# A change to a kernel

A Trainium2 kernel in Tile. Each change is traced through the code before it is run; then its result is given, and at the end why.

## The inputs

From the reference program:

~~~python
kernel_name = 'mk_decoder_postln_d4_seqx_r8_9a095b'
~~~

The reference program's inputs, by name, type and shape:

~~~text
x: float32 [16, 128, 128]
ctx_1024: float32 [16, 128, 128]
mask_BxSxS2_ik1: int32 [16, 128, 128]
mask_BxS2_if1: int32 [16, 128]
L0_attn_W_ih: float32 [80, 128]
L0_attn_W_hh: float32 [80, 20]
L0_attn_b_ih: float32 [80]
L0_attn_b_hh: float32 [80]
L0_attn_W_mu: float32 [3, 20]
L0_attn_b_mu: float32 [3]
L0_attn_W_sig: float32 [1, 20]
L0_attn_b_sig: float32 [1]
L0_xattn_Wq: float32 [128, 128]
L0_xattn_bq: float32 [128]
L0_xattn_Wk: float32 [128, 128]
L0_xattn_bk: float32 [128]
L0_xattn_Wv: float32 [128, 128]
L0_xattn_bv: float32 [128]
L0_xattn_Wo: float32 [128, 128]
L0_xattn_bo: float32 [128]
L0_ffn_g_info: float32 [12, 2, 128]
L0_ffn_W_qkv: float32 [128, 384]
L0_ffn_W_proj: float32 [128, 128]
L0_ffn_b_proj: float32 [128]
L1_attn_Wqkv: float32 [384, 128]
L1_attn_bqkv: float32 [384]
L1_attn_Wout: float32 [128, 128]
L1_attn_bout: float32 [128]
L1_attn_gamma: float32 [128]
L1_attn_beta: float32 [128]
L1_xattn_Wq: float32 [128, 128]
L1_xattn_bq: float32 [128]
L1_xattn_Wk: float32 [128, 128]
L1_xattn_bk: float32 [128]
L1_xattn_Wv: float32 [128, 128]
L1_xattn_bv: float32 [128]
L1_ffn_ln1_g: float32 [128]
L1_ffn_ln1_b: float32 [128]
L1_ffn_w1: float32 [512, 128]
L1_ffn_b1: float32 [512]
L1_ffn_ln2_g: float32 [512]
L1_ffn_ln2_b: float32 [512]
L1_ffn_w2: float32 [128, 512]
L1_ffn_b2: float32 [128]
L2_attn_q_w1: float32 [128, 512]
L2_attn_q_b1: float32 [512]
L2_attn_q_w2: float32 [512, 128]
L2_attn_q_b2: float32 [128]
L2_attn_k_w1: float32 [128, 512]
L2_attn_k_b1: float32 [512]
L2_attn_k_w2: float32 [512, 128]
L2_attn_k_b2: float32 [128]
L2_attn_v_w1: float32 [128, 512]
L2_attn_v_b1: float32 [512]
L2_attn_v_w2: float32 [512, 128]
L2_attn_v_b2: float32 [128]
L2_attn_proj_w: float32 [128, 128]
L2_attn_proj_b: float32 [128]
L2_xattn_Wq: float32 [128, 128]
L2_xattn_bq: float32 [128]
L2_xattn_Wk: float32 [128, 128]
L2_xattn_bk: float32 [128]
L2_xattn_Wv: float32 [128, 128]
L2_xattn_bv: float32 [128]
L2_xattn_Wo: float32 [128, 128]
L2_xattn_bo: float32 [128]
L2_ffn_ln1_g: float32 [128]
L2_ffn_ln1_b: float32 [128]
L2_ffn_w1: float32 [512, 128]
L2_ffn_b1: float32 [512]
L2_ffn_ln2_g: float32 [512]
L2_ffn_ln2_b: float32 [512]
L2_ffn_w2: float32 [128, 512]
L2_ffn_b2: float32 [128]
L3_attn_Wq: float32 [128, 128]
L3_attn_bq: float32 [128]
L3_attn_Wk: float32 [128, 8]
L3_attn_bk: float32 [8]
L3_attn_Wv: float32 [128, 8]
L3_attn_bv: float32 [8]
L3_attn_Wo: float32 [128, 128]
L3_attn_bo: float32 [128]
L3_xattn_ln_m_g: float32 [128]
L3_xattn_ln_m_b: float32 [128]
L3_xattn_ln_l_g: float32 [128]
L3_xattn_ln_l_b: float32 [128]
L3_xattn_Wq: float32 [128, 1024]
L3_xattn_Wkv: float32 [128, 2048]
L3_xattn_Wout: float32 [1024, 128]
L3_ffn_Wg: float32 [8, 128]
L3_ffn_W1: float32 [8, 512, 128]
L3_ffn_b1: float32 [8, 512]
L3_ffn_Wo: float32 [128, 256]
L3_ffn_bo: float32 [128]
~~~

## The kernel

This version passes the check below. Parts that the changes do not touch are left out, as marked.

~~~python
import numpy as _np
import concourse.bass as bass
import concourse.tile as tile
from concourse import mybir
from contextlib import ExitStack
F32 = mybir.dt.float32
F32R = mybir.dt.float32r
BF16 = mybir.dt.bfloat16
I32 = mybir.dt.int32
AF = mybir.ActivationFunctionType
ALU = mybir.AluOpType
AX = mybir.AxisListType
PSUM = bass.MemoryType.PSUM
DRAM = bass.MemoryType.DRAM
B, S, D, H, DK = 16, 128, 128, 16, 8
NG, GB = 4, 4
NT = GB * S
EPS = 1e-5
N2, N3, N4, N8 = 4, 2, 2, 2
NR, NV, NZ = 11, 3, 3
RING = {"M": "01", "E": "23", "ME": "0213"}
SKEW = 3.0
NORM_S = tuple(range(12))
H_S = (8,)
G2_P = 1
Q_S = 0
Y_S = ()
MAXY = 5.0
BOTH = (3,)
SKEW2 = 6.0
BIG = 1e30
MAGIC = 12582912.0
_PERM = _np.array([(2 * hp + j) * DK + d for j in range(2) for d in range(DK) for hp in range(8)])
def _blocks(w):
    k, n = w.shape
    return w.reshape(k // 128, 128, n).transpose(1, 0, 2).reshape(128, -1)
_ROT = _np.array([2, 3, 0, 1])
def layout(i):
    W = {}
    c = _np.ascontiguousarray
    W["l0a"] = c(i["L0_attn_W_ih"].T)
    W["l0x"] = _np.concatenate([i["L0_xattn_Wq"].T[:, _PERM], i["L0_xattn_Wk"].T[:, _PERM],
                                i["L0_xattn_Wv"].T, i["L0_xattn_Wo"].T], 1)
    q = i["L0_ffn_W_qkv"]
    W["l0f"] = _np.concatenate([q[:, :128][:, _PERM], q[:, 128:256][:, _PERM], q[:, 256:], i["L0_ffn_W_proj"]], 1)
    q = i["L1_attn_Wqkv"].T
    W["l1a"] = _np.concatenate([q[:, :128][:, _PERM], q[:, 128:256][:, _PERM], q[:, 256:], i["L1_attn_Wout"].T], 1)
    W["l1x"] = _np.concatenate([i["L1_xattn_Wq"], i["L1_xattn_Wk"], i["L1_xattn_Wv"]], 1)
    W["l1f"] = _np.concatenate([i["L1_ffn_w1"].T, _blocks(i["L1_ffn_w2"].T)], 1)
    W["l2a1"] = _np.concatenate([i["L2_attn_q_w1"], i["L2_attn_k_w1"], i["L2_attn_v_w1"]], 1)
    W["l2a2"] = _np.concatenate([_blocks(i["L2_attn_q_w2"][:, _PERM]), _blocks(i["L2_attn_k_w2"][:, _PERM]),
                                 _blocks(i["L2_attn_v_w2"]), i["L2_attn_proj_w"]], 1)
    W["l2x"] = _np.concatenate([i["L2_xattn_Wq"].T[:, _PERM], i["L2_xattn_Wk"].T[:, _PERM],
                                i["L2_xattn_Wv"].T, i["L2_xattn_Wo"].T], 1)
    W["l2f"] = _np.concatenate([i["L2_ffn_w1"].T, _blocks(i["L2_ffn_w2"].T)], 1)
    dk = _PERM % DK
    rot = _np.where(dk < 4, (_PERM - dk) + _ROT[dk % 4], _PERM)
    rk = _np.where(dk < 4, _ROT[dk % 4], dk)
    W["l3a"] = _np.concatenate([i["L3_attn_Wq"][:, _PERM], i["L3_attn_Wq"][:, rot],
                                i["L3_attn_Wk"][:, dk], i["L3_attn_Wk"][:, rk],
                                _np.tile(i["L3_attn_Wv"], (1, H)), i["L3_attn_Wo"]], 1)
    W["l3xq"] = _blocks(i["L3_xattn_Wq"].T)
    W["l3xk"] = _blocks(i["L3_xattn_Wkv"][:, :1024].T)
    W["l3xv"] = i["L3_xattn_Wkv"][:, 1024:]
    W["l3xo"] = _blocks(i["L3_xattn_Wout"])
    W["l3f1"] = i["L3_ffn_W1"].reshape(8 * 512, 128).T
    W["l3fo"] = _np.concatenate([_blocks(i["L3_ffn_Wo"].T), i["L3_ffn_Wg"].T], 1)
    cols = [("l0x_bq", i["L0_xattn_bq"][_PERM]), ("l0x_bk", i["L0_xattn_bk"][_PERM]),
            ("l0x_bv", i["L0_xattn_bv"]),
            ("l1a_bq", i["L1_attn_bqkv"][:128][_PERM]), ("l1a_bk", i["L1_attn_bqkv"][128:256][_PERM]),
            ("l1x_bq", i["L1_xattn_bq"]), ("l1x_bk", i["L1_xattn_bk"]),
            ("l1f_g1", i["L1_ffn_ln1_g"]), ("l1f_b1", i["L1_ffn_ln1_b"]),
            ("l2a_q2", i["L2_attn_q_b2"][_PERM]), ("l2a_k2", i["L2_attn_k_b2"][_PERM]), ("l2a_v2", i["L2_attn_v_b2"]),
            ("l2x_bq", i["L2_xattn_bq"][_PERM]), ("l2x_bk", i["L2_xattn_bk"][_PERM]), ("l2x_bv", i["L2_xattn_bv"]),
            ("l3a_bq", i["L3_attn_bq"][_PERM]), ("l3a_bqr", i["L3_attn_bq"][rot]),
            ("l3a_bk", i["L3_attn_bk"][dk]), ("l3a_bkr", i["L3_attn_bk"][rk]), ("l3a_bv", _np.tile(i["L3_attn_bv"], H)),
# ... lines 77 to 99 left out
    W = {k: c(v) for k, v in W.items()}
# ... lines 101 to 105 left out
    C = _np.ones((128, S), f)
# ... lines 107 to 121 left out
    K = {"id": _np.eye(128, dtype=f),
         "rel": (t[None] / (t[:, None] + f(1))).astype(f),
         "tril": _np.tril(_np.ones((128, 128), f)),
         "triu": _np.triu(_np.ones((128, 128), f)),
         "cos": C, "sin": Sn, "head": head,
         "ones": _np.ones((128, 16), f),
         "m5": (t[:, None] >= 5).astype(f)}
    kc, o = {}, 0
    for n, v in K.items():
        kc[n] = (o, v.shape[1])
        o += v.shape[1]
    W["konst"] = c(_np.concatenate(list(K.values()), 1))
    W["k80"] = c(_np.concatenate([hd, selq], 1))
    W["k16"] = c(_np.tile(((t + 1) / f(128))[None], (16, 1)).astype(f))
    sel = _np.zeros((8, 8, 128), f)
    for e in range(8):
        sel[e, e] = 1
    W["sel8"] = c(sel.reshape(8, 1024))
    meta = {"cols": {n: k for k, (n, _) in enumerate(cols)}, "konst": kc}
    ro, o = {}, 0
    for n, v in rows:
        ro[n] = (o, v.size)
        o += v.size
    meta["rows"] = ro
    return W, meta
class Decoder:
    def __init__(self, ctx, tc, ap, meta):
        self.ctx, self.tc, self.nc, self.ap, self.meta = ctx, tc, tc.nc, ap, meta
        nc = self.nc
        P = lambda n, bufs=1, **k: ctx.enter_context(tc.tile_pool(name=n, bufs=bufs, **k))
        self.cp = P("const")
        self.xp = P("x", 6)
        self.wk = P("work", 2)
        self.sm = P("small", 4)
        self.dp = P("dram", 2, space=DRAM)
        self.ps = P("ps", 8, space=PSUM)
        self.rr = 0
        self.set = 0
        self.done = {}
        self.held = {}
        self.ks = {}
        self.nring = {}
        self.layer = {}
        self.values = False
        self.nvp = 0
        self.rot = 0
        cp = self.cp
        kt = cp.tile([128, ap["konst"].shape[1]], F32, name="kt")
        nc.sync.dma_start(kt[:, :128], ap["konst"][:, :128])
        self.k = {n: kt[:, o:o + w] for n, (o, w) in meta["konst"].items()}
        self.ident = self.k["id"]
        self.xs = []
        for g in range(NG):
            x = self.xp.tile([128, GB, D], F32, name="x", tag=f"x{g}", bufs=1)
            nc.sync.dma_start(x, ap["x"][g * GB:(g + 1) * GB].rearrange("b t d -> t b d"))
            self.xs.append(x)
        self.kt = kt
        self.cols = cp.tile([128, ap["cols"].shape[1]], F32, name="cols")
        self.scol = {}
        self._rows = {}
    def constants(self):
        nc, cp, ap = self.nc, self.cp, self.ap
        nc.sync.dma_start(self.kt[:, 128:], ap["konst"][:, 128:])
        nc.sync.dma_start(self.cols, ap["cols"])
        self.identb = cp.tile([128, 128], BF16, name="identb")
        nc.vector.tensor_copy(self.identb, self.ident)
        self.half = cp.tile([128, 16], F32, name="half")
        nc.vector.memset(self.half, -0.5)
        self.nmagic = cp.tile([128, 1], F32, name="nmagic")
        nc.vector.memset(self.nmagic, -MAGIC)
        self.onesf = cp.tile([128, 128], F32, name="onesf")
        nc.vector.memset(self.onesf, 1.0)
        self.onesb = cp.tile([1, 128], BF16, name="onesb")
        nc.vector.memset(self.onesb, 1.0)
        dram = lambda n, sh, dt=BF16: self.dp.tile(sh, dt, name=n, bufs=1)
        self.dram = dram
        self.Dq = [dram(f"Dq{n}", [8, 128, NT]) for n in range(NG)]
        self.Dk = [dram(f"Dk{n}", [8, 128, NT]) for n in range(NG)]
        self.Dk7 = [dram(f"Dl{n}", [8, 128, NT]) for n in range(NG)]
        self.kz = [cp.tile([128, 8, 2, S], BF16, name=f"kz{n}") for n in range(NZ)]
        self.nkz = 0
        for kz in self.kz:
            for j in range(2):
                nc.vector.memset(kz[64 * j:64 * j + 64, :, 1 - j, :], 0.0)
        self.vp = [cp.tile([128, H, 32], F32, name=f"vp{n}") for n in range(NV)]
        for vp in self.vp:
            nc.gpsimd.memset(vp, 0.0)
            for h in range(2):
                nc.gpsimd.memset(vp.rearrange("p (t i) c -> p t i c", i=2)[:, :, h, 16 + h:17 + h], 1.0)
    def T2(self, shape, name, dt=F32):
        return self.wk.tile(shape, dt, name=name, tag=f"T2_{self.set}", bufs=N2)
    def T3(self, shape, name, dt=F32):
        return self.wk.tile(shape, dt, name=name, tag=f"T3_{self.set}", bufs=N3)
    def T4(self, shape, name, dt=F32):
        return self.wk.tile(shape, dt, name=name, tag=f"T4_{self.set}", bufs=N4)
    def T8(self, shape, name, dt=F32):
        return self.wk.tile(shape, dt, name=name, tag=f"T8_{self.set}", bufs=N8)
    def S(self, shape, name, dt=F32, bufs=1):
        return self.sm.tile(shape, dt, name=name, tag=f"{name}_{self.set}", bufs=bufs)
    def bank(self, name="bk", dt=F32, which=None):
        h = self.held.get(self.set)
        if which is None:
            which = "o"
            if h:
                self.rot += 1
                which = "o" if self.rot % (len(RING[h]) + 1) == 0 else h
        tag = f"own{self.set}"
        if which != "o":
            r = RING.get(which) or which
            n = self.nring[which] = self.nring.get(which, 0) + 1
            tag = "ring" + r[n % len(r)]
        return self.ps.tile([128, 512 if dt == F32 else 1024], dt, name=name, tag=tag, bufs=1)
    def acquire(self, which="ME"):
        assert self.set not in self.held
        while True:
            for w in which:
                if w not in self.held.values():
                    self.held[self.set] = w
                    return w
            yield 0.5
    def release(self):
        del self.held[self.set]
    def row(self, n):
        if n not in self._rows:
            o, w = self.meta["rows"][n]
            t = self.cp.tile([128, w], F32, name="r_" + n, tag="R1", bufs=NR)
            self.nc.sync.dma_start(t, self.ap["rows"][:, o:o + w].to_broadcast([128, w]))
            self._rows[n] = t
        return self._rows[n]
    def wide_row(self, n):
        o, w = self.meta["rows"][n]
        t = self.T2([128, w], "r_" + n)
        self.nc.sync.dma_start(t, self.ap["rows"][:, o:o + w].to_broadcast([128, w]))
        return t
    def col(self, n, p=128):
        c = self.meta["cols"][n]
        return self.cols[:p, c:c + 1]
    def scaled_col(self, n, s):
        if n not in self.scol:
            t = self.cp.tile([128, 1], F32, name="sc_" + n)
            self.nc.vector.tensor_scalar(t, self.col(n), s, None, ALU.mult)
            self.scol[n] = t
        return self.scol[n]
    def load(self, src, shape, name, T, dt=F32):
        t = T(shape, name, F32 if dt == F32R else dt)
        self.nc.sync.dma_start(t, src)
        return t.bitcast(F32R) if dt == F32R else t
    def wait(self, n):
        while n not in self.done:
            yield 0.25
        return self.done[n]
    def evac(self, out, in_, eng=None):
        if eng is None:
            self.rr += 1
            eng = "sv"[self.rr % 2]
        if eng == "s":
            self.nc.scalar.copy(out, in_)
        else:
            self.nc.vector.tensor_copy(out, in_)
    def pmul(self, out, in_, s):
        self.nc.gpsimd.tensor_scalar(out, in_, s, 0.0, ALU.mult, ALU.add)
    def psub(self, out, a, b):
        self.nc.gpsimd.tensor_tensor(out, a, b, ALU.subtract)
    def padd(self, out, a, b):
        self.nc.gpsimd.tensor_tensor(out, a, b, ALU.add)
    def transpose4(self, x, eng=None, out=None, dt=F32):
        nc = self.nc
        pt = self.bank("ptr", dt)
        for b in range(GB):
            nc.tensor.transpose(pt[:, b * S:(b + 1) * S], x[:, b, :], self.ident if dt == F32 else self.identb)
        if out is None:
            out = self.T2([128, NT], "xT", dt)
        self.evac(out, pt[:, :NT], eng)
        return out
    def bias_x(self, x, row):
        r = self.row(row) if isinstance(row, str) else row
        self.padd(x, x, r.unsqueeze(1).to_broadcast([128, GB, D]))
        return x
# ... lines 300 to 313 left out
    def norm(self, out, z, nm, rs, n=GB, eng="p"):
        if eng == "s":
            nr = self.S([128, n], "nr")
            self.nc.gpsimd.tensor_tensor(nr, nm, rs, ALU.mult)
        for b in range(n):
            if eng == "s":
                self.nc.scalar.activation(out[:, b, :], z[:, b, :], AF.Identity, bias=nr[:, b:b + 1], scale=rs[:, b:b + 1])
            else:
                self.nc.gpsimd.tensor_scalar(out[:, b, :], z[:, b, :], nm[:, b:b + 1], rs[:, b:b + 1], ALU.add, ALU.mult)
    def post_ln(self, z):
        x = self.xp.tile([128, GB, D], F32, name="x", tag=f"x{self.set}", bufs=1)
        self.norm(x, z, *self.stats(z), eng="s" if self.layer.get(self.set) in NORM_S else "p")
        return x
    def resid(self, ps, xb):
        z = self.T2([128, GB, D], "z")
        self.nc.vector.tensor_tensor(z, ps, xb, ALU.add)
        return self.post_ln(z)
    def split3(self, f, ps=None, bias=None, scale=None, pool=False):
        nc = self.nc
        P3 = self.T3([128, 3, NT], "P3", BF16)
# ... lines 334 to 346 left out
    def to_dram(self, P3, which, Dt):
        nc = self.nc
        if which == "q":
            for lo, n, o in ((0, 3, 0), (0, 2, 3), (0, 1, 5)):
                nc.sync.dma_start(Dt[o:o + n].rearrange("s p t -> p s t"), P3[:, lo:lo + n, :])
        else:
            for part, n, o in ((0, 3, 0), (1, 2, 3), (2, 1, 5)):
                nc.sync.dma_start(Dt[o:o + n].rearrange("s p t -> p s t"),
                                  P3[:, part:part + 1, :].to_broadcast([128, n, NT]))
    def from_dram(self, Dt):
        st = self.T8([128, 8, NT], "stk", BF16)
        for j in range(2):
            self.nc.sync.dma_start(st[64 * j:64 * j + 64].rearrange("p h t -> p (h t)"),
                                   Dt.rearrange("s (j d hp) t -> j s d (hp t)", j=2, d=DK)[j])
        return st
    def row_max(self, qs, ks, K=48, add=None):
# ... lines 363 to 366 left out
        Dm = self.dp.tile([2, 32, 2 * S], BF16, name="Dm", tag=f"Dm{self.set}", bufs=1)
        yield from self.acquire("M")
        for b in range(GB):
            t = slice(b * S, b * S + S)
            for i in range(2):
# ... lines 372 to 375 left out
                for u in range(4):
                    hp = 4 * i + u
                    for j in range(2):
                        nc.tensor.matmul(pj[j][:, u * S:(u + 1) * S], qs[64 * j:64 * j + 64, hp, t], ks[64 * j:64 * j + 64, hp, t],
                                         start=add is None, stop=True, skip_group_check=True)
                for j in range(2):
                    nc.vector.tensor_reduce(mx[:, b, j, 4 * i:4 * i + 4], pj[j].rearrange("p (h k) -> p h k", h=4), AX.X, ALU.max, negate=True)
# ... lines 383 to 398 left out
    def spread(self, ks, b):
        self.nkz = (self.nkz + 1) % NZ
        kz = self.kz[self.nkz]
        for j in range(2):
            r = slice(64 * j, 64 * j + 64)
            self.pmul(kz[r, :, j, :], ks[r, :, b * S:b * S + S], 1.0)
        return kz
    def exp_half(self, b, i, qs, ks, kz, ring, add=None, post=None):
# ... lines 407 to 410 left out
        for j in range(2):
# ... lines 412 to 415 left out
            for u in range(4):
                hp = 4 * i + u
                nc.tensor.matmul(ps[:, u * S:(u + 1) * S], ks[r, hp, t] if kz is None else kz[:, hp, j, :], qs[r, hp, t],
                                 start=add is None, stop=True, skip_group_check=True)
            o = pv[:, :, j, :]
            a = ps.rearrange("p (h q) -> p h q", h=4)
# ... lines 422 to 426 left out
    def v_into(self):
        self.nvp = (self.nvp + 1) % NV
        vp = self.vp[self.nvp]
        return vp, bass.AP(vp.tensor, vp.offset, [vp.ap[0], [64, 8], [40, 2], [1, 8]])
    def v_proj(self, xT, w, bias=None):
        nc = self.nc
        vs = self.T3([128, GB, D], "vs")
        pv = self.bank("pv")
        for b in range(GB):
            nc.tensor.matmul(pv[:, b * D:(b + 1) * D], xT[:, b * S:(b + 1) * S], w, start=True, stop=True)
        if bias is None:
            self.evac(vs.rearrange("p b c -> p (b c)"), pv)
        else:
            nc.vector.tensor_tensor(vs, pv.rearrange("p (b c) -> p b c", b=GB), bias.unsqueeze(1).to_broadcast([128, GB, D]), ALU.add)
        return vs
    def v_copy(self, vs, b):
        vp, o = self.v_into()
        self.pmul(o, vs[:, b, :].rearrange("p (t i d) -> p t i d", i=2, d=8), 1.0)
        return vp
    def weighted(self, i, pT, vp, po, bb):
        nc = self.nc
        c = (2 * bb + i) * S
        for h in (0, 2, 4, 6, 1, 3, 5, 7):
            r = 32 * (h // 2)
            nc.tensor.matmul(po[r:r + 32, c:c + S], vp[:, 8 * i + h, :], pT[:, h, :],
                             start=c == 0 and h % 2 == 0, stop=h % 2 == 1, skip_group_check=True)
    def normalise(self, oT, at, b0, den_eps=None, which=None):
        nc = self.nc
        pq = self.bank("pq", which=which)
        for c in range(4):
            nc.tensor.transpose(pq[:, c * S:(c + 1) * S], oT[:, c * S:(c + 1) * S], self.ident)
        q4 = pq.rearrange("p (t c) -> p t c", c=32)
        rd = self.S([128, 16, 2], "rd")
# ... lines 460 to 467 left out
    def out_proj(self, at, n, o, atT=None):
        wo = self.load(self.ap[n][:, o:o + 128], [128, D], "wo", self.T2)
        if atT is None:
            atT = self.transpose4(at)
        ps = self.bank("pout")
        for b in range(GB):
            self.nc.tensor.matmul(ps[:, b * D:(b + 1) * D], atT[:, b * S:(b + 1) * S], wo, start=True, stop=True)
        return ps.rearrange("p (b d) -> p b d", b=GB)
    def attend(self, qs, ks, vs, add=None, post=None, den_eps=None, zeros=True):
        at = self.T3([128, GB, D], "at")
        yield from self.acquire("E")
        ring = "E"
        if self.layer[self.set] in BOTH and "M" not in self.held.values():
            ring = "ME"
            self.held[-1] = "M"
        prev, outs = None, []
        for b in range(GB + 1):
            for i in range(2):
                if b == GB and i == 1:
                    break
                new = None
                if b < GB:
                    if i == 0:
                        vp = self.v_copy(vs, b)
                        kz = self.spread(ks, b) if zeros and add is None else None
                    new = b, i, self.exp_half(b, i, qs, ks, kz, ring, add, post), vp
                if prev:
                    pb, pi, pT, pvp = prev
                    if pi == 0 and pb % 2 == 0:
                        po = self.bank("po", which="o")
                    self.weighted(pi, pT, pvp, po, pb % 2)
                    if pi == 1 and pb % 2 == 1:
                        oT = self.T2([128, 512], "oT")
                        self.evac(oT, po, "s")
                        outs.append(oT)
                prev = new
                yield 1.2
                if b == 3 and i == 0:
                    self.normalise(outs[0], at, 0, den_eps, ring)
        self.release()
# ... lines 508 to 511 left out
    def proj(self, w, xT):
        ps = self.bank("ppr")
        self.nc.tensor.matmul(ps, w, xT, start=True, stop=True)
        return ps
    def fold_bias(self, wo, bv, row):
        nc = self.nc
        pb = self.bank("pb")
        nc.tensor.matmul(pb[:, :D], bv.to_broadcast([128, 128]), wo, start=True, stop=True)
        r = self.cp.tile([128, D], F32, name="fb_" + row)
        o, w = self.meta["rows"][row]
        nc.sync.dma_start(r, self.ap["rows"][:, o:o + w].to_broadcast([128, w]))
        nc.vector.tensor_tensor(r, pb[:, :D], r, ALU.add)
        self.done["bo_" + row[:3]] = r
# ... lines 525 to 553 left out
    def prep(self, layers):
# ... lines 555 to 599 left out
        if 11 in layers:
            for e in range(8):
                yield from self.prep_hl("l3f1", e * 512, 512, f"l3f{e}")
            self.iota8 = self.cp.tile([128, 8], F32, name="iota8")
            for e in range(8):
                nc.vector.memset(self.iota8[:, e:e + 1], 8.0 - e)
            self.hb = self.cp.tile([128, 16], F32, name="hb")
# ... lines 607 to 609 left out
            self.wo3 = self.cp.tile([128, 264], F32, name="wo3")
            nc.sync.dma_start(self.wo3, self.ap["l3fo"])
            self.done["l3f"] = True
        if 9 in layers:
            r8 = DK ** -0.5
            self.cm = self.cp.tile([128, S], BF16, name="cm")
            self.cmT = self.cp.tile([128, S], BF16, name="cmT")
            nc.vector.tensor_scalar(self.cm, self.k["tril"], 1.0, BIG, ALU.subtract, ALU.mult)
            nc.vector.tensor_scalar(self.cmT, self.k["triu"], 1.0, BIG, ALU.subtract, ALU.mult)
            self.cs8 = self.cp.tile([128, 2, S], F32, name="cs8")
# ... lines 620 to 624 left out
    def hilo(self, w, hl):
        nc = self.nc
        self.pmul(hl[:, 0, :], w, 1.0)
        self.psub(hl[:, 1, :], w, hl[:, 0, :].bitcast(F32))
    def prep_hl(self, n, o, w, key):
        t = self.load(self.ap[n][:, o:o + w], [128, w], "wst", self.T2)
        hl = self.T4([128, 2, w], "whl", F32R)
        self.hilo(t, hl)
        Dw = self.dram("D" + key, [128, 2, w], F32)
        self.nc.sync.dma_start(Dw, hl.bitcast(F32))
        self.done[key] = Dw
        yield
    def ternary(self, n, dt1, dt2):
        nc = self.nc
        for m, dt in ((0, dt1), (1, dt2)):
# ... lines 640 to 642 left out
            al = self.cp.tile([128, 1], F32, name=f"tqs_{n}{m}")
            pa = self.bank("pa")
            nc.tensor.matmul(pa[:, 0:1], self.onesf, a, start=True, stop=True)
            nc.vector.tensor_scalar(al, pa[:, 0:1], 1.0 / (128 * 512), 1e-5, ALU.mult, ALU.max)
            r = self.S([128, 1], "tqr")
            nc.vector.reciprocal(r, al)
            t = self.T2([128, 512], "tqt")
            nc.gpsimd.tensor_scalar(t, w, r, MAGIC, ALU.mult, ALU.add)
            nc.gpsimd.tensor_scalar(t, t, MAGIC, 1.0, ALU.subtract, ALU.min)
            o = self.T2([128, 512], "tq", dt)
            nc.gpsimd.tensor_scalar(o, t, -1.0, 0.0, ALU.max, ALU.add)
            mem = F32 if dt == F32R else dt
            Dt = self.dram(f"Dt{n}{m}", [128, 512], mem)
            nc.sync.dma_start(Dt, o if mem == dt else o.bitcast(F32))
            self.done[f"{n}{m}"] = Dt, al
            yield
    def ln_T(self, y, gn, bn, hi, lo, eng):
        nc = self.nc
        pt = self.bank("ptr")
        for b in range(GB):
            nc.tensor.transpose(pt[:, b * S:(b + 1) * S], y[:, b, :], self.ident)
        yT = self.T2([128, NT], "yT")
        nc.scalar.activation(yT, pt, AF.Identity, bias=self.col(bn), scale=self.col(gn))
        eng.tensor_copy(hi, yT)
        self.psub(lo, yT, hi.bitcast(F32))
    def lstm(self, x):
        with self.tc.high_priority():
            s = self.lstm_start(x)
        yield 0.1
        yield from self.lstm_steps(*s)
    def lstm_start(self, x):
        nc = self.nc
        E = 20
        lp = self.ctx.enter_context(self.tc.tile_pool(name="lstm", bufs=1))
        wih = self.T2([128, 80], "wih")
        nc.sync.dma_start(wih, self.ap["l0a"])
        whh = lp.tile([22, 80], F32, name="whh")
        nc.sync.dma_start(whh, self.ap["hh"])
        wmu = lp.tile([21, 4], F32, name="wmu")
        nc.sync.dma_start(wmu, self.ap["mu"])
        k16 = self.load(self.ap["k16"], [B, S], "k16", self.T2)
        hs = self.T8([22, S, B], "hs")
        h0 = lp.tile([22, B], F32, name="h0")
        nc.vector.memset(hs, 1.0)
        nc.vector.memset(h0, 1.0)
        nc.vector.memset(h0[:E], 0.0)
        U = [lp.tile([E, 4, B], F32, name=f"U{n}") for n in range(2)]
        nc.vector.memset(U[0], 0.0)
        xTs = []
        for g in range(NG):
            self.set = g
            xTs.append(self.transpose4(x[g]))
        wx = lp.tile([128, 4, E], F32, name="wx")
        wh = lp.tile([22, 4, E], F32, name="wh")
        for w, v in ((wx, wih), (wh, whh)):
            nc.vector.tensor_scalar(w.rearrange("p n e -> p (n e)"), v, 0.5, None, ALU.mult)
            nc.vector.tensor_copy(w[:, 2, :], v[:, 2 * E:3 * E])
        nc.vector.tensor_scalar(wh[:E], wh[:E], 0.5, None, ALU.mult)
        nc.vector.tensor_scalar(wmu[:E], wmu[:E], 0.5, None, ALU.mult)
        nc.vector.tensor_scalar(wmu[:, 1:2], wmu[:, 1:2], 1.0 / S, None, ALU.mult)
        return lp, xTs, wx, wh, wmu, k16, hs, h0, U
    def lstm_steps(self, lp, xTs, wx, wh, wmu, k16, hs, h0, U):
        nc = self.nc
        E = 20
        pz = self.bank("pz")
        TB = 4
        for t0 in range(0, S, TB):
            with self.tc.high_priority():
                p3, p1 = self.bank("pg", which="E"), self.bank("pgo", which="M")
                p3 = p3[:, :48 * TB].rearrange("p (t g b) -> p t g b", g=3, b=B)
                p1 = p1[:, :16 * TB].rearrange("p (t g b) -> p t g b", g=1, b=B)
                gate = lambda n: (p3, n) if n < 3 else (p1, 0)
                for n in range(4):
                    q, m = gate(n)
                    for g in range(NG):
                        nc.tensor.matmul(q[:E, :, m, g * GB:(g + 1) * GB], wx[:, n, :],
                                         xTs[g].rearrange("p (b t) -> p t b", b=GB)[:, t0:t0 + TB, :],
                                         start=(m == 0 and g == 0), stop=False, skip_group_check=True)
                for tt in range(TB):
                    t = t0 + tt
                    u, v = U[t % 2], U[(t + 1) % 2]
                    for n in range(4):
                        q, m = gate(n)
                        nc.tensor.matmul(q[:E, tt, m, :], wh[:, n, :], hs[:, t - 1, :] if t else h0, start=False, stop=True, skip_group_check=True)
                    if t:
                        nc.tensor.matmul(pz[:B, 4 * t - 4:4 * t], hs[:21, t - 1, :], wmu, start=True, stop=True, skip_group_check=True)
                    nc.scalar.activation(u[:, 0:3, :], p3[:E, tt], AF.Tanh)
                    og = lp.tile([E, B], F32, name="og", tag="og", bufs=2)
                    nc.scalar.activation(og, p1[:E, tt, 0, :], AF.Tanh)
                    ab = lp.tile([E, 2, B], F32, name="ab", tag="ab", bufs=2)
                    nc.vector.scalar_tensor_tensor(ab, u[:, 0:2, :], 1.0, u[:, 2:4, :], ALU.add, ALU.mult)
                    nc.vector.scalar_tensor_tensor(v[:, 3, :], ab[:, 1, :], 0.5, ab[:, 0, :], ALU.mult, ALU.add)
                    th = lp.tile([E, B], F32, name="th", tag="th", bufs=2)
                    nc.scalar.activation(th, v[:, 3, :], AF.Tanh, scale=0.5)
                    nc.vector.scalar_tensor_tensor(hs[:E, t, :], og, 1.0, th, ALU.add, ALU.mult)
            yield TB * 0.7
        nc.tensor.matmul(pz[:B, 4 * S - 4:4 * S], hs[:21, S - 1, :], wmu, start=True, stop=True, skip_group_check=True)
        z4 = pz[:B].rearrange("p (t n) -> p n t", n=4)
        w3 = self.T3([B, 2, S], "w3")
        nc.vector.scalar_tensor_tensor(w3[:, 1, :], z4[:, 2, :], 0.0, k16, ALU.max, ALU.mult)
        nc.scalar.activation(w3[:, 0, :], z4[:, 0, :], AF.Relu)
        nc.vector.scalar_tensor_tensor(w3[:, 1, :], z4[:, 1, :], 0.0, w3[:, 1, :], ALU.max, ALU.add)
        ms = self.T2([B, 2, S], "mu")
        nc.scalar.activation(ms[:, 1, :], z4[:, 3, :], AF.Tanh, scale=0.5)
        nc.vector.tensor_tensor_scan(ms[:, 0, :], w3[:, 0, :], w3[:, 1, :], 0.0, ALU.mult, ALU.add)
        pt = self.bank("ptw")
        for n in (1, 0):
            nc.tensor.transpose(pt[:, n * B:n * B + B], ms[:, n, :], self.ident[:B, :B])
        nmu = lp.tile([128, B], F32, name="nmu")
        sg = lp.tile([128, B], F32, name="sg")
        nc.vector.tensor_scalar(nmu, pt[:, :B], -1.0, None, ALU.mult)
        nc.vector.tensor_scalar(sg, pt[:, B:2 * B], 1.0, None, ALU.add)
        nc.vector.scalar_tensor_tensor(sg, sg, -0.5, sg, ALU.mult, ALU.mult)
        nc.vector.reciprocal(sg, sg)
        self.done["lstm"] = nmu, sg
        yield
    def l0_attn(self, x, g):
        nc = self.nc
        nmu, sg = yield from self.wait("lstm")
        yield SKEW * g
        w = self.T2([128, GB, S], "wpos")
        ss = self.S([128, GB], "ss")
        for b in range(GB):
            bb = g * GB + b
            nc.vector.tensor_scalar(w[:, b, :], self.k["rel"], nmu[:, bb:bb + 1], None, ALU.add)
            nc.vector.scalar_tensor_tensor(w[:, b, :], w[:, b, :], sg[:, bb:bb + 1], w[:, b, :], ALU.mult, ALU.mult)
        nc.scalar.activation(w, w, AF.Exp)
        self.nc.gpsimd.affine_select(w, w, [[0, GB], [-1, S]], ALU.is_ge, 0.0, 0, 1)
        sq = self.T2([128, GB, S], "sq")
        nc.scalar.activation(sq, w, AF.Square)
        nc.vector.tensor_reduce(ss, sq, AX.X, ALU.add)
        nc.vector.tensor_scalar(ss, ss, 1e-24, None, ALU.max)
# ... lines 775 to 784 left out
    def mha_x(self, x, g, li, pre, masks=False):
# ... lines 786 to 792 left out
        W = self.load(self.ap[pre][:, :384], [128, 384], "w_" + pre, self.T3)
# ... lines 794 to 804 left out
        yield from self.row_max(qs, ks, add=add)
# ... lines 806 to 809 left out
    def l0_masks(self, g):
        nc = self.nc
        mi = self.load(self.ap["mask_BxSxS2_ik1"][g * GB:(g + 1) * GB].rearrange("b q k -> q b k"), [128, GB, S], "mi", self.T2, I32)
        mm = self.T2([128, 2, NT], "mm", BF16)
        mn, mT = mm[:, 0].rearrange("p (b k) -> p b k", b=GB), mm[:, 1]
        nc.vector.tensor_scalar(mn, mi, 0.0, -1e10, ALU.is_equal, ALU.mult)
        self.transpose4(mn, dt=BF16, out=mT)
        return [mn[:, b, :] for b in range(GB)], [mT[:, b * S:(b + 1) * S] for b in range(GB)]
    def l0_qg(self):
        nc = self.nc
        self.k80 = self.cp.tile([80, 136], F32, name="k80")
        nc.sync.dma_start(self.k80, self.ap["k80"])
        qg = self.cp.tile([128, 2, DK, 8], F32, name="qg")
# ... lines 823 to 832 left out
        self.sim = self.cp.tile([128, B], F32, name="sim")
        self.nsim = 0
        self.qg = qg
    def l0_sim(self):
        nc, sim = self.nc, self.sim
        nc.vector.tensor_scalar(sim, sim, 1.0 / H, None, ALU.mult)
        pt = self.bank("pts")
        nc.tensor.transpose(pt[:B, :S], sim, self.ident)
        mm = self.S([B, 2], "mm")
        nc.vector.tensor_reduce(mm[:, 0:1], pt[:B, 5:S], AX.X, ALU.max)
        nc.vector.tensor_reduce(mm[:, 1:2], pt[:B, 5:S], AX.X, ALU.min)
        nc.vector.tensor_scalar(mm[:, 1:2], mm[:, 1:2], -1.0, None, ALU.mult)
        pt = self.bank("pts")
        nc.tensor.transpose(pt[:1, 0:16], mm[:, 0:1], self.ident[:16, :16])
        nc.tensor.transpose(pt[:1, 16:32], mm[:, 1:2], self.ident[:16, :16])
        m2 = self.S([1, 2], "m2")
        nc.vector.tensor_reduce(m2, pt[:1, :32].rearrange("p (a b) -> p a b", a=2), AX.X, ALU.max)
# ... lines 850 to 856 left out
        pr = self.cp.tile([128, NG, 4, GB], F32, name="pr")
# ... lines 858 to 866 left out
    def l0_ffn(self, x, g):
# ... lines 868 to 873 left out
        W = self.load(self.ap["l0f"][:, :384], [128, 384], "w_l0f", self.T3)
# ... lines 875 to 917 left out
        pt = self.bank("ptp")
        nc.tensor.transpose(pt[:16, :S], pr[:, g].rearrange("p r b -> p (r b)"), self.ident)
        pb = self.S([16, S], "pb", BF16)
        nc.vector.tensor_copy(pb, pt[:16, :S])
        Dp = self.dp.tile([4, NT], BF16, name="Dp", tag=f"Dp{self.set}", bufs=1)
# ... lines 923 to 931 left out
        for b in range(GB):
            nc.tensor.matmul(pr5[:80, b * S:(b + 1) * S], br[:, b].rearrange("p h q -> p (h q)"), kf[:, b * S:(b + 1) * S],
                             start=b == 0, stop=False, skip_group_check=True)
        nc.tensor.matmul(pr5[:80, :], self.onesb[:, :80], rb, start=False, stop=True, skip_group_check=True)
        mx = self.S([80, GB], "mx5")
        nc.vector.tensor_reduce(mx, pr5[:80].rearrange("p (b k) -> p b k", b=GB), AX.X, ALU.max, negate=True)
# ... lines 938 to 943 left out
        for b in range(GB):
            nc.tensor.transpose(pt5[:, b * 80:(b + 1) * 80], p5[:, b, :], self.ident[:80, :80])
        p5T = self.T2([128, GB, 80], "p5T")
        self.evac(p5T.rearrange("p b c -> p (b c)"), pt5[:, :320])
# ... lines 948 to 958 left out
        yield from self.row_max(qs, ks, K=50)
# ... lines 960 to 966 left out
    def l1_attn(self, x, g):
        nc = self.nc
        r8 = DK ** -0.5
        W = self.load(self.ap["l1a"][:, :384], [128, 384], "w_l1a", self.T3)
# ... lines 971 to 988 left out
        def post(o, p, j):
            if j == 0:
                nc.vector.tensor_tensor(o, p, tri.unsqueeze(1).to_broadcast([128, 4, S]), ALU.mult)
            else:
                nc.scalar.copy(o, p)
                nc.gpsimd.affine_select(o, o, [[0, 4], [1, S]], ALU.is_ge, 0.0, 0, -1)
        at = yield from self.attend(qs, ks, vs, post=post, den_eps=1e-4, zeros=False)
        ps = self.out_proj(at, "l1a", 384)
        z = self.T2([128, GB, D], "z")
# ... lines 998 to 1004 left out
    def l1_xattn(self, x, g):
        nc = self.nc
        W = self.load(self.ap["l1x"], [128, 384], "w_l1x", self.T3)
# ... lines 1008 to 1024 left out
        pS = self.bank("ps1")
        nc.tensor.matmul(pS, self.onesb, mrow, start=True, stop=False, skip_group_check=True)
        for b in range(GB):
            t = slice(b * S, b * S + S)
            nc.tensor.matmul(pS[:, t], q[:, t], k[:, t], start=False, stop=True, skip_group_check=True)
        mx = self.S([128, GB], "mx1")
        nc.vector.tensor_reduce(mx, pS.rearrange("p (b k) -> p b k", b=GB), AX.X, ALU.max, negate=True)
# ... lines 1032 to 1047 left out
    def l1_ffn(self, x, g):
# ... lines 1049 to 1062 left out
        for b in range(GB):
            t = slice(b * S, b * S + S)
            ph = self.bank("ph")
            nc.tensor.matmul(ph, hi[:, t], t1, start=True, stop=False)
            nc.tensor.matmul(ph, lo[:, t], t1, start=False, stop=True)
            nc.vector.scalar_tensor_tensor(h[:, b, :], ph, a1, c1, ALU.mult, ALU.add)
            nc.scalar.activation(h[:, b, :], h[:, b, :], AF.Gelu)
# ... lines 1070 to 1076 left out
        for k in range(4):
            pt = self.bank("pth")
            for b in range(GB):
                nc.tensor.transpose(pt[:, b * S:(b + 1) * S], h[:, b, 128 * k:128 * k + 128], self.ident)
            nc.scalar.activation(hT[:, k, :], pt, AF.Identity, bias=self.col(f"l1f_b2{k}"), scale=self.col(f"l1f_g2{k}"))
            if k % 2:
# ... lines 1083 to 1094 left out
    def mm3(self, ps, wh, wl, xh, xl, first=True, last=True):
        nc = self.nc
        nc.tensor.matmul(ps, wh, xh, start=first, stop=False)
        nc.tensor.matmul(ps, wh, xl, start=False, stop=False)
        nc.tensor.matmul(ps, wl, xh, start=False, stop=last)
    def xT_hilo(self, x):
        nc = self.nc
        pt = self.bank("ptr")
        for b in range(GB):
            nc.tensor.transpose(pt[:, b * S:(b + 1) * S], x[:, b, :], self.ident)
        hi = self.T2([128, NT], "hi", F32R)
        lo = self.T2([128, NT], "lo", F32R)
        nc.scalar.copy(hi, pt)
        nc.vector.tensor_tensor(lo, pt, hi.bitcast(F32), ALU.subtract)
        return hi, lo
# ... lines 1110 to 1170 left out
    def ctx_values(self, g):
# ... lines 1172 to 1175 left out
        for n in range(4):
            Dv = yield from self.wait(f"l3v{n}")
            wv = self.load(Dv, [128, 2, 256], "wv3", self.T3, F32R)
            for b0 in (0, 2):
                pv = self.bank("pcv")
                for bb in range(2):
                    o, t = pv[:, bb * 256:bb * 256 + 256], slice((b0 + bb) * S, (b0 + bb + 1) * S)
                    nc.tensor.matmul(o, ch[:, 0, t], wv[:, 0, :], start=True, stop=False)
                    nc.tensor.matmul(o, ch[:, 1, t], wv[:, 0, :], start=False, stop=False)
                    nc.tensor.matmul(o, ch[:, 0, t], wv[:, 1, :], start=False, stop=True)
                cv = self.T2([128, 2, 256], "cv")
                self.evac(cv.rearrange("p b n -> p (b n)"), pv, "s")
# ... lines 1188 to 1243 left out
    def l3_attn(self, x, g):
        nc = self.nc
        yield from self.wait("l3a")
        W = self.load(self.ap["l3a"][:, :640], [128, 640], "w_l3a", self.T3)
# ... lines 1248 to 1265 left out
        yield from self.row_max(qs, ks, add=[self.cm] * GB)
# ... lines 1267 to 1270 left out
    def l3_xattn(self, x, g):
# ... lines 1272 to 1283 left out
        for b in range(GB):
            nc.tensor.transpose(pt[:, b * S:(b + 1) * S], y[:, b, :], self.ident)
        yT = self.T2([128, NT], "yT")
        nc.scalar.activation(yT, pt, AF.Identity, bias=self.col("l3x_bl"), scale=self.col("l3x_gl"))
# ... lines 1288 to 1295 left out
        def scores(bb, b, hp, tt, vs, oT, k):
            t = slice(bb * S, bb * S + S)
            kf = kh[:, b].rearrange("p c t -> p (c t)")
            klf = kl[:, b].rearrange("p c t -> p (c t)")
            pS = self.bank("pS3", which=r)
            for u in range(2):
                o = pS[:, u * 256:(u + 1) * 256]
                nc.tensor.matmul(o, tt[:, 0, u, t], kf, start=True, stop=False)
                nc.tensor.matmul(o, tt[:, 1, u, t], kf, start=False, stop=False)
                nc.tensor.matmul(o, tt[:, 0, u, t], klf, start=False, stop=True)
            mx = self.S([128, 2], "mx3", bufs=3)
            nc.vector.tensor_reduce(mx, pS.rearrange("p (h k) -> p h k", h=2), AX.X, ALU.max, negate=True)
            p = self.T2([128, 2, 256], "p3")
            s = self.S([128, 2], "s3", bufs=3)
            for u in range(2):
                nc.scalar.activation(p[:, u, :], pS[:, u * 256:(u + 1) * 256], AF.Exp, bias=mx[:, u:u + 1], accum_out=s[:, u:u + 1])
            nc.vector.reciprocal(s, s)
            for u in range(2):
                self.pmul(p[:, u, :], p[:, u, :], s[:, u:u + 1])
            def rest():
                pt = self.bank("ptp3", which="o")
                for u in range(2):
                    for c2 in range(2):
                        nc.tensor.transpose(pt[:, (2 * u + c2) * S:(2 * u + c2 + 1) * S], p[:, u, c2 * S:(c2 + 1) * S], self.ident)
                pT = self.T2([128, 4, S], "pT3")
                self.evac(pT.rearrange("p a t -> p (a t)"), pt)
                po = self.bank("po3", which="o")
                for c2 in range(2):
                    for u in range(2):
                        hv = (2 * hp + u) * 64
                        nc.tensor.matmul(po[64 * u:64 * u + 64, :S], vs[:, c2, bb, hv:hv + 64], pT[:, 2 * u + c2, :],
                                         start=c2 == 0, stop=c2 == 1, skip_group_check=True)
                self.evac(oT[:, k, b * S:b * S + S], po[:, :S])
            return rest
        for ho in range(2):
            oT = self.T8([128, 4, NT], "oT3")
            for hq in range(2):
                n = 2 * ho + hq
                Dv = yield from self.wait(f"l3v{n}")
                wv = self.load(Dv, [128, 2, 256], "wv3", self.T3, F32R)
                for b0 in (0, 2):
                    while pend:
                        pend.pop(0)()
                    vs = self.T4([128, 2, 2, 256], "v3")
                    nc.sync.dma_start(vs[:, 0], Dc[n][:, b0:b0 + 2, :])
                    pv = self.bank("pv3", which="o")
                    for bb in range(2):
                        o, kb = pv[:, bb * 256:bb * 256 + 256], (kh[:, b0 + bb, 1, :], kl[:, b0 + bb, 1, :])
                        nc.tensor.matmul(o, kb[0], wv[:, 0, :], start=True, stop=False)
                        nc.tensor.matmul(o, kb[1], wv[:, 0, :], start=False, stop=False)
                        nc.tensor.matmul(o, kb[0], wv[:, 1, :], start=False, stop=True)
                    self.evac(vs[:, 1].rearrange("p b n -> p (b n)"), pv)
                    yield 2.5
                    for hp in range(2):
                        m = self.load(Dm[2 * n + hp], [128, 2, 2, 128], "m3", self.T3, F32R)
                        tt = self.T4([128, 2, 2, 256], "t3", F32R)
                        pt = self.bank("pt3", which=r)
                        for u in range(2):
                            self.mm3(pt[:, u * 256:u * 256 + 256], m[:, 0, u, :], m[:, 1, u, :], kh[:, b0:b0 + 2, 1, :], kl[:, b0:b0 + 2, 1, :])
                        nc.scalar.copy(tt[:, 0].rearrange("p u t -> p (u t)"), pt)
                        nc.vector.tensor_tensor(tt[:, 1].rearrange("p u t -> p (u t)"), pt, tt[:, 0].rearrange("p u t -> p (u t)").bitcast(F32), ALU.subtract)
                        for bb in range(2):
                            pend.append(scores(bb, b0 + bb, hp, tt, vs, oT, 2 * hq + hp))
                            if len(pend) > 1:
                                pend.pop(0)()
                            yield 2.5
            wo = self.load(self.ap["l3xo"][:, 512 * ho:512 * ho + 512], [128, 512], "wo3", self.T2)
            while pend:
                pend.pop(0)()
            pf = self.bank("pf3", which="o")
            for b in range(GB):
                for hp in range(4):
                    nc.tensor.matmul(pf[:, b * D:(b + 1) * D], oT[:, hp, b * S:(b + 1) * S], wo[:, hp * 128:(hp + 1) * 128], start=hp == 0, stop=hp == 3)
            nc.vector.tensor_tensor(z, pf.rearrange("p (b d) -> p b d", b=GB), x if ho == 0 else z, ALU.add)
            yield 3
        x = self.post_ln(z)
        yield 12
        return x
    def l3_ffn(self, x, g):
        nc = self.nc
        yield from self.wait("l3f")
        wo = self.wo3
        pt = self.bank("ptr")
        for b in range(GB):
            nc.tensor.transpose(pt[:, b * S:(b + 1) * S], x[:, b, :], self.ident)
        xT = self.T3([128, NT], "xT")
        xh = self.T2([128, NT], "hi", F32R)
        xl = self.T2([128, NT], "lo", F32R)
        nc.scalar.copy(xT, pt)
        nc.vector.tensor_copy(xh, xT)
        self.psub(xl, xT, xh.bitcast(F32))
        pg = self.bank("pg8")
        for b in range(GB):
            nc.tensor.matmul(pg[:, b * 8:(b + 1) * 8], xT[:, b * S:(b + 1) * S], wo[:, 256:264], start=True, stop=True)
        sh = [128, GB, 8]
        gt, at = self.T3([128, 384], "gt"), [0]
        def T(n, s=sh):
            w = s[1] * (s[2] if len(s) == 3 else 1)
            a = gt[:, at[0]:at[0] + w]
            at[0] += w
            return a.rearrange("p (b e) -> p b e", b=GB) if len(s) == 3 else a
        bc = lambda a: a.unsqueeze(2).to_broadcast(sh)
        p3 = pg[:, :32].rearrange("p (b e) -> p b e", b=GB)
        m = T("gm", [128, GB])
        nc.vector.tensor_reduce(m, p3, AX.X, ALU.max)
        pr = T("gp")
        nc.vector.tensor_tensor(pr, p3, bc(m), ALU.subtract)
        nc.scalar.activation(pr, pr, AF.Exp)
        nc.vector.tensor_reduce(m, pr, AX.X, ALU.add)
        nc.vector.reciprocal(m, m)
# ... lines 1406 to 1437 left out
        pt = self.bank("ptc")
        nc.tensor.transpose(pt[:32, :S], ch.rearrange("p b e -> p (b e)"), self.ident)
        ct = self.T3([32, S], "gct")
        self.evac(ct, pt[:32, :S])
        Dm = self.dp.tile([32, S], F32, name="Dcb", tag=f"Dcb{self.set}", bufs=1)
# ... lines 1443 to 1445 left out
        G = self.T8([128, 2, NT], "G3")
# ... lines 1447 to 1463 left out
                yield 2
        z = self.T2([128, GB, D], "z")
        bo = self.row("l3f_bo")
        for b in range(GB):
            nc.vector.scalar_tensor_tensor(z[:, b, :], bo, cs[:, b:b + 1], x[:, b, :], ALU.mult, ALU.add)
        py = self.bank("py", which=str(g))
        for b in range(GB):
            for k in range(2):
                nc.tensor.matmul(py[:, b * D:(b + 1) * D], G[:, k, b * S:(b + 1) * S], wo[:, k * 128:k * 128 + 128], start=k == 0, stop=k == 1)
        nc.vector.tensor_tensor(z, py.rearrange("p (b d) -> p b d", b=GB), z, ALU.add)
        return self.post_ln(z)
    def group(self, g, x, layers, out):
        fs = {0: self.l0_attn, 2: self.l0_ffn, 3: self.l1_attn, 4: self.l1_xattn, 5: self.l1_ffn, 6: self.l2_attn,
              8: self.l2_ffn, 9: self.l3_attn, 10: self.l3_xattn, 11: self.l3_ffn}
        yield from self.wait("prep")
        if 1 in layers:
            self.ks[g] = self.from_dram(self.Dk[g])
        if min(layers) > 0:
            yield SKEW * g
        for li in sorted(layers):
            self.layer[g] = li
            if li == 1:
                x = yield from self.mha_x(x, g, li, "l0x", True)
            elif li == 7:
                x = yield from self.mha_x(x, g, li, "l2x")
            else:
                x = yield from fs[li](x, g)
        self.nc.sync.dma_start(out[g * GB:(g + 1) * GB].rearrange("b t d -> t b d"), x)
        yield
def build(tc, ap, out, meta, layers=range(12)):
    nc = tc.nc
    with ExitStack() as ctx:
        d = Decoder(ctx, tc, ap, meta)
        layers = set(layers)
        d.values = 10 in layers
        n = 0
        threads = [[0.0, d.prep(layers), -1]]
        if 0 in layers:
            threads.append([-1.0, d.lstm(d.xs), 3])
        for g in range(NG):
            threads.append([0.5 + 0.1 * g, d.group(g, d.xs[g], layers, out), g])
        while threads:
            t = min(threads, key=lambda t: t[0])
            d.set = t[2]
            if d.set < 0:
                n += 1
                d.set = n % 3
            try:
                c = next(t[1])
                t[0] += 1.0 if c is None else c
            except StopIteration:
                threads.remove(t)
_DIRECT = ("x", "ctx_1024", "mask_BxSxS2_ik1", "mask_BxS2_if1")
def kernel(**inputs):
    import concourse.bacc as _bacc
    from concourse.bass_utils import run_bass_kernel_spmd as _run
    i = {k: _np.asarray(v) for k, v in inputs.items()}
    arrays, meta = layout(i)
    for n in _DIRECT:
        arrays[n] = _np.ascontiguousarray(i[n])
    nc = _bacc.Bacc("TRN2", target_bir_lowering=False, num_devices=1)
    ap = {n: nc.dram_tensor("in_" + n, a.shape, mybir.dt.from_np(a.dtype), kind="ExternalInput").ap() for n, a in arrays.items()}
    out = nc.dram_tensor("out_0", (B, S, D), F32, kind="ExternalOutput").ap()
    with tile.TileContext(nc, schedule_with_timeline_sim=True) as tc:
        build(tc, ap, out, meta)
    r = _run(nc, [{"in_" + n: a for n, a in arrays.items()}], core_ids=[0])
    return r.results[0]["out_0"]
~~~

## The check

Each version is built for the chip and then run in the instruction-level simulator with its race detector on. The run must end, and the outputs must be finite and agree with the reference within bounds. A version can fail by a data race, a semaphore race, a deadlock, NaN or inf, wrong values, a read of memory that it has not written, or a refusal by the build. The simulator fills memory that was never written with NaN and refuses most reads of bytes that still belong to an earlier tile. Tile gives a tile its slot at its first write; tiles of one tag take their slots in the order in which the code first writes them, while other ready work may be reordered; a deadlock over slots is found when the kernel is built.

## Change 1, to the kernel above

~~~diff
--- before.py
+++ after.py
@@ -28,6 +28,10 @@
 MAXY = 5.0
 BOTH = (3,)
 SKEW2 = 6.0
+WARM = 6
+WT = 1
+WD = 0
+PB = 0
 BIG = 1e30
 MAGIC = 12582912.0
 _PERM = _np.array([(2 * hp + j) * DK + d for j in range(2) for d in range(DK) for hp in range(8)])
@@ -165,6 +169,7 @@
         self.values = False
         self.nvp = 0
         self.rot = 0
+        self.inprep = False
         cp = self.cp
         kt = cp.tile([128, ap["konst"].shape[1]], F32, name="kt")
         nc.sync.dma_start(kt[:, :128], ap["konst"][:, :128])
@@ -225,7 +230,7 @@
             if h:
                 self.rot += 1
                 which = "o" if self.rot % (len(RING[h]) + 1) == 0 else h
-        tag = f"own{self.set}"
+        tag = f"own{PB if self.inprep else self.set}"
         if which != "o":
             r = RING.get(which) or which
             n = self.nring[which] = self.nring.get(which, 0) + 1
@@ -686,8 +691,9 @@
         nc.vector.memset(hs, 1.0)
         nc.vector.memset(h0, 1.0)
         nc.vector.memset(h0[:E], 0.0)
-        U = [lp.tile([E, 4, B], F32, name=f"U{n}") for n in range(2)]
-        nc.vector.memset(U[0], 0.0)
+        U = [lp.tile([128, 4, B], F32, name=f"U{n}") for n in range(2)]
+        for u in U:
+            nc.vector.memset(u, 0.0)
         xTs = []
         for g in range(NG):
             self.set = g
@@ -720,13 +726,16 @@
                                          start=(m == 0 and g == 0), stop=False, skip_group_check=True)
                 for tt in range(TB):
                     t = t0 + tt
-                    u, v = U[t % 2], U[(t + 1) % 2]
+                    u, v = U[t % 2][:E], U[(t + 1) % 2][:E]
                     for n in range(4):
                         q, m = gate(n)
                         nc.tensor.matmul(q[:E, tt, m, :], wh[:, n, :], hs[:, t - 1, :] if t else h0, start=False, stop=True, skip_group_check=True)
                     if t:
                         nc.tensor.matmul(pz[:B, 4 * t - 4:4 * t], hs[:21, t - 1, :], wmu, start=True, stop=True, skip_group_check=True)
                     nc.scalar.activation(u[:, 0:3, :], p3[:E, tt], AF.Tanh)
+                    if t >= WT and WARM:
+                        nc.tensor.matmul(pz[64:96, :64 * WARM], self.ident[:, :32], self.kt[:, :64*WARM],
+                                         start=True, stop=True, skip_group_check=True)
                     og = lp.tile([E, B], F32, name="og", tag="og", bufs=2)
                     nc.scalar.activation(og, p1[:E, tt, 0, :], AF.Tanh)
                     ab = lp.tile([E, 2, B], F32, name="ab", tag="ab", bufs=2)
@@ -1505,6 +1514,7 @@
         while threads:
             t = min(threads, key=lambda t: t[0])
             d.set = t[2]
+            d.inprep = t[2] < 0
             if d.set < 0:
                 n += 1
                 d.set = n % 3
~~~

### Trace

1. The diff, hunk by hunk.
 - Constants `WARM = 6`, `WT = 1`, `WD = 0`, `PB = 0`. `WD` is unused in the printed lines.
 - `self.inprep = False` in `__init__`.
 - `bank`: the `own` tag becomes `own0` while `inprep` is true, where it was `own{self.set}`.
 - `lstm_start`: `U[0]`, `U[1]` grow from `[20, 4, B]` to `[128, 4, B]`, and both are zeroed.
 - `lstm_steps`: `u`, `v` are sliced `[:E]`. A new matmul writes `pz[64:96, :384]` from `self.ident[:, :32]` and `self.kt[:, :384]` when `t >= 1`.
 - `build`: `d.inprep = t[2] < 0` before each `next`.

2. `inprep` and the bank tag. `build` sets it before every step, so it is true only while the prep generator runs. The lstm thread has `t[2] = 3` and groups have 0 to 3. `lstm_start` changes `self.set` to g for its transposes, but `inprep` is false there, so its tags remain `own0` to `own3`. Inside one prep step the set was already fixed, so two allocations in one step shared a tag before as well. What changes is that consecutive prep steps all use `own0`.
 Can prep take `own0` while group 0 keeps a bank across a yield, such as `po` in `attend`? Groups start with `yield from self.wait("prep")`, and the old rotation n % 3 reached `own0` too. Whether prep continues with banks after setting that key lies in left-out lines of `prep`. In the printed prep helpers (`prep_hl`, `ternary`), `pa` is allocated and consumed before the `yield`. No printed line shows a bank held across a prep yield, so nothing is counted here.

3. `U`. At t = 0, `u = U[0][:20]` and `v = U[1][:20]`. The activation writes `u[:, 0:3]`, the first `scalar_tensor_tensor` reads `u[:, 0:2]` and `u[:, 2:4]`, and slot 3 of `U[0]` is zero from the memset. The second op writes `v[:, 3, :]`. At t = 1 the two swap and `U[1]` slot 3 holds the t = 0 cell. At t = 127, `u = U[1]` and `v = U[0]`, the same pattern. The memset of `U[1]` comes in `lstm_start`, before any step writes it. The free size per partition is 4 * 16 * 4 = 256 bytes as before, since fewer partitions reserve the same bytes. This part keeps its values.

4. New matmul, legality. The stationary operand is `ident[:, :32]`: K = 128, M = 32. The moving operand is `kt[:, :384]`: 128 partitions, 384 fp32 columns, under the 512 limit. Output is 32 partitions from 64, a quadrant start, with 384 * 4 = 1536 bytes in one 2048-byte bank. Is `kt` wide enough? `konst` begins with `id`, `rel`, `tril`, `triu`, each 128 wide, so columns 0 to 383 are `id`, `rel` and `tril`. Bounds are satisfied.

5. New matmul, accumulation bits. Does `start=True` in bank `pz` harm the collected projections? Those sit at `pz[:16]`, quadrant 0, and the new write is quadrant 2. As the Trainium skill page on PSUM states, the first-matmul flag clears bits over the bank times the quadrants written, and clears no data. Each projection is a single `start=True, stop=True` write of 4 columns, so nothing accumulates in it. `z4` is `pz[:B]`, so rows 64 to 95 are never read. Values in quadrant 0 survive.

6. New matmul, engine conflict on the bank. During the step loop only TensorE touches `pz`; Scalar and Vector read it after the last projection, with Tile tracking the bank. The gates `p3` and `p1` live in ring banks, and a read of `p3` by the activation beside a warm write to `pz` concerns different banks. TensorE's writes are issued on one queue and matmuls complete in program order per the TensorE skill page. No collision follows.

7. New matmul, who wrote the moving operand? `__init__` contains `nc.sync.dma_start(kt[:, :128], ap["konst"][:, :128])`, covering columns 0 to 127 only. Columns 128 onward come from `constants`: `nc.sync.dma_start(self.kt[:, 128:], ap["konst"][:, 128:])`. `build` does not call `constants`, nor do the printed `lstm`, `lstm_start` or `lstm_steps`. `group` does not either, and it waits on "prep". The call must therefore be in the left-out part of `prep`, or something reached from it.

8. Order of the threads, by hand. Initially prep is at 0.0, lstm at -1.0, groups at 0.5, 0.6, 0.7, 0.8.
 - Pick 1: lstm at -1.0. It runs `lstm_start`, then `yield 0.1`, giving -0.9.
 - Pick 2: the minimum is still lstm at -0.9. It enters `lstm_steps`, allocates `pz`, and runs t0 = 0 with tt = 0, 1, 2, 3 before `yield TB * 0.7`, giving -0.9 + 2.8 = 1.9.
 - Pick 3: prep at 0.0, its very first step.
 In pick 2, t = 0 fails `t >= WT`, while t = 1, 2 and 3 each emit the warm matmul. Three reads of `kt[:, 0:384]` are therefore traced before any write of `kt[:, 128:]` exists.

9. Could the scheduler rescue this by placing the DMA first? Dependencies follow the traced accesses: a read traced before a write gives a write-after-read edge, so the DMA of columns 128 onward must follow those three matmuls. On every legal schedule columns 128 to 383 hold nothing at t = 1. Is an earlier use of the later columns hidden in passing code? The lstm code uses `self.ident`, which is `kt[:, 0:128]`, and `l0_attn` uses `self.k["rel"]` only after waiting on "prep" in `group`. So only the new line reads ahead.

10. What the read yields. 256 of the 384 fp32 columns on all 128 partitions are unwritten and filled with NaN in the simulator. The product in `pz[64:96, 128:384]` is NaN as well. These rows never reach `z4`, so the final output would be unaffected in value; the event is the read itself. From t0 = 4 on, at time 1.9, prep has had its step at 0.0 and the later warm matmuls may well be supplied, but the first three are already emitted.

11. Weighing. The U change, the quadrant choice and the operand shapes hold. The `own0` tag depends partly on left-out prep lines and shows no fault in print. The read of `kt[:, 128:384]` at t = 1 precedes its only writer in trace order, and does so on every schedule. It is met early, during the first LSTM block. The forecast is a failure by reading never-written memory; a report worded as NaN on the way is the near alternative, and a pass is possible only if the simulator lets NaN operands through into the unread rows.

Verdict before the run: it reads memory that it has not written, or goes out of bounds (chance of passing: 8 in 100).

### Result

The version read memory that it had not written, or went out of bounds.

~~~text
RuntimeError: Attempt to read data for sbuf tensor kt_72 (id: 6) accessed memory that's partially uninitialized
~~~

## Trying a fix

Steps 7 to 9 found this fault: `kt_72` in the message is the tile `kt`, read by the `WARM` matmul before columns 128 to 383 are loaded. The repair must load 384 columns in `__init__`, since only lines there precede the lstm thread.

~~~diff
--- before.py
+++ after.py
@@ -173,5 +173,5 @@
         cp = self.cp
         kt = cp.tile([128, ap["konst"].shape[1]], F32, name="kt")
-        nc.sync.dma_start(kt[:, :128], ap["konst"][:, :128])
+        nc.sync.dma_start(kt[:, :384], ap["konst"][:, :384])
         self.k = {n: kt[:, o:o + w] for n, (o, w) in meta["konst"].items()}
         self.ident = self.k["id"]
@@ -187,5 +187,5 @@
     def constants(self):
         nc, cp, ap = self.nc, self.cp, self.ap
-        nc.sync.dma_start(self.kt[:, 128:], ap["konst"][:, 128:])
+        nc.sync.dma_start(self.kt[:, 384:], ap["konst"][:, 384:])
         nc.sync.dma_start(self.cols, ap["cols"])
         self.identb = cp.tile([128, 128], BF16, name="identb")
~~~

The matmul reads at most column 383, and all of that now arrives by a DMA traced before the first step. `constants` loads the disjoint rest, so no column is left out or written twice. No tile, slot or bank is added, and the build already accepted the `own0` tags. What remains is a fault later in the run that the early stop hid, such as the quadrant 2 writes beside the projections in `pz`; step 5 speaks against it. Chance of passing: 90 in 100.

The patched version passed the check.

The run confirms that loading columns 0 to 383 first cures the fault; the patched version was not run on a chip. The warm matmul stays. The longer load now stands before the `x` loads. "must load 384 columns in `__init__`" is too strong: `lstm_start` also runs before the matmul and could hold the load, as `build` could before its loop. No run tested the larger `U` alone.

## Why change 1 failed

The rule that decides the case is that the operands of a plain matmul (not a transpose) must be written before it reads them; it comes from the check, and it holds for operands whose product nobody reads. Before the change, the early LSTM lines used only the identity columns of the constant tile, and `self.k["rel"]` was read only behind the wait for "prep".

By the code, what the unloaded columns hold would not reach a chip's results: the product lands in `pz[64:96]`, while `z4` reads only `pz[:B]`, and the PSUM page confines the flag clearing to the quadrant written.

The trace in hindsight. Steps 7 and 8 decided it, and both hold: the first limits the initial load, the second puts three warm matmuls ahead of prep's first step. Step 7 placed the call to `constants` in left-out lines, but the order in step 8 makes its place there irrelevant. Step 2 left open whether prep holds `own0` across a yield. The failing run does not settle that, but the patched version keeps `PB` and `inprep`, so its pass speaks for them in the simulator. It also keeps the warm matmul and the new `U`, in line with steps 3 to 6. Step 11's doubt about read against NaN is settled as a refused read.

To carry over. When a filler instruction borrows a wide constant tile as a dummy operand, check which columns have been loaded when the generator order first traces it, including columns whose product nobody reads.
